# A change to a kernel

A Trainium2 kernel in raw Bass. Each change is traced through the code before it is run; then its result is given, and at the end why.

## The inputs

From the reference program:

~~~python
kernel_name = 'mk_audio_tower_d1_tok_audfeat1024_r4_69e794'
~~~

The reference program's inputs, by name, type and shape:

~~~text
x: float32 [32, 750, 256]
L0_tok_h0: float32 [8]
L0_attn_Wk: float32 [256, 256]
L0_attn_Wr: float32 [256, 256]
L0_attn_Wo: float32 [256, 256]
L0_attn_time_decay: float32 [256]
L0_attn_time_first: float32 [256]
L0_ffn_router_w: float32 [256, 8]
L0_ffn_router_b: float32 [8]
L0_ffn_W1: float32 [8, 256, 1024]
L0_ffn_b1: float32 [8, 1024]
L0_ffn_W2: float32 [8, 1024, 256]
L0_ffn_b2: float32 [8, 256]
~~~

## The kernel

This version passes the check below. Parts that the changes do not touch are left out, as marked.

~~~python
from contextlib import ExitStack
import concourse.bass as bass
from concourse import mybir
ALU = mybir.AluOpType
ACT = mybir.ActivationFunctionType
F32 = mybir.dt.float32
F32R = mybir.dt.float32r
BF16 = mybir.dt.bfloat16
I32 = mybir.dt.int32
U32 = mybir.dt.uint32
AX = mybir.AxisListType
P = 128
B, T_IN, C = 32, 750, 256
TAPS = 8
T_MID = (T_IN + TAPS - 1) // 2
T = (T_MID + TAPS - 1) // 2
LEFT = TAPS - 2
NTOK = B * T
PAIRS = B // 2
HC = C // P
SEQ = 2 * HC
TP = T + 1
REST = T - P
K_FIRST = (4 * (P - 1) + 4) // P
# ... lines 25 to 29 left out
PAIR_TOK = 2 * T
E, FF = 8, 1024
FC = FF // P
TS = 384
R = TS // P
NT = (2 * NTOK + E * (TS - 1)) // TS
MAXT = NTOK // TS
REG = NTOK + TS
NC = NT + 1
ROW = C + 3
LIST = E * REG + TS
NOGRP = E * REG // R
WROW = 2 * FF + FC * C + FC
W2AT, B1AT = 2 * FF, 2 * FF + FC * C
# ... lines 44 to 49 stand in the diff
ROW1, ROW2 = BAND1 + 2 * (KM - 1), BAND2 + KM - 1
class Pair:
    def __init__(self, g, s):
        self.g, self.s = g, s
    def at(self, per_pair, more=0):
        return self.g * (2 * per_pair) + (per_pair * self.s + more)
    def first(self):
        return isinstance(self.g, int) and self.g == 0 and self.s == 0
    def last(self):
        return isinstance(self.g, int) and 2 * self.g + self.s == PAIRS - 1
    def slot_at(self, per_use, more=0):
        return self.g * per_use + more
# ... lines 62 to 64 left out
        def sb(name, shape, dt=F32):
            return ctx.enter_context(nc.sbuf_tensor(name, shape, dt))
# ... lines 67 to 80 left out
            body(*(Pair(n + (ahead - 1 - (lag + 1 - s) // 2), (s - lag) % 2) for lag in range(STEPS)))
    for i in range(until, PAIRS + STEPS - 1):
        body(*pairs(i))
def tokens_to_experts(nc, x, taps, taps_down, wkT, wrT, woT, decay, first, rw, rb, out, rows, lists, tables):
    ctx = ExitStack()
    def sb(name, shape, dt=F32):
        return ctx.enter_context(nc.sbuf_tensor(name, shape, dt))
    def ps(name, n=1):
        return ctx.enter_context(nc.psum_tensor(name, [P, 512 * n], F32))
    def sem(name):
        return ctx.enter_context(nc.semaphore(name))
    with ctx:
# ... lines 93 to 99 stand in the diff
        ident = tables.ident
        before, ones = sb("before", [P, P], BF16), sb("ones", [P, P], BF16)
        filt = sb("filt", [P, K_FIRST, P])
        filt_rest = sb("filt_rest", [P, K_REST, 2, P])
        eid_i, eid = sb("eid_i", [P, E], I32), sb("eid", [P, E])
        reg_i = sb("reg_i", [P, E], I32)
# ... lines 106 to 111 stand in the diff
        st1, st2 = sb("st1", [P, 3, 6]), sb("st2", [P, 3, 6])
        mv1, mv2 = sb("mv1", [P, 3, 2]), sb("mv2", [P, 3, 2])
        ve1, rs1, mr1, nb1 = (sb(n, [P, 3]) for n in ("ve1", "rs1", "mr1", "nb1"))
        ve2, rs2, mr2, nb2 = (sb(n, [P, 3]) for n in ("ve2", "rs2", "mr2", "nb2"))
        xn = sb("xn", [P, 3, C])
        xnT = sb("xnT", [P, HC, PAIR_TOK])
        kpad = sb("kpad", [P, 2, SEQ, TP])
# ... lines 119 to 131 stand in the diff
        x2T = sb("x2T", [P, HC, 3 * P])
        lg, eq, cand, oh1, lg2, cand2, oh2, place, pl1 = (
            sb(n, [P, 3, E]) for n in ("lg", "eq", "cand", "oh1", "lg2", "cand2", "oh2", "place", "pl1"))
        sel = sb("sel", [P, 3, E], BF16)
        m1, m2, i1, i2, dm, ed, ed1 = (sb(n, [P, 3]) for n in ("m1", "m2", "i1", "i2", "dm", "ed", "ed1"))
        slots, tid = sb("slots", [P, 2, 6], U32), sb("tid", [P, 2, 3], U32)
        jcol_i, jcol, lim_i, part_i, part = tables.jcol_i, tables.jcol, tables.lim_i, tables.part_i, tables.part
        ej, table, e_no = tables.ej, tables.table, eid
        cnt, nts, ends_t, start_t, onesE = (sb(n, [P, E]) for n in ("cnt", "nts", "ends_t", "start_t", "onesE"))
        grp_e = sb("grp_e", [P, E])
        more = sb("more", [P, E, MAXT])
        past, oh, pick = (sb(n, [P, NC, E]) for n in ("past", "oh", "pick"))
        ecl, grp, live, idx_f = (sb(n, [P, NC]) for n in ("ecl", "grp", "live", "idx_f"))
        conv_ps, wo_ps, kr_ps = ps("conv_ps", 2), ps("wo_ps", 2), [ps("kr_ps0"), ps("kr_ps1")]
        tp_ps, cnt_ps = ps("tp_ps"), ps("cnt_ps")
        x2_ps = tp_ps[:, 0:3 * P], wo_ps[:, 512:512 + 3 * P]
        lg_ps = cnt_ps[:, 0:24].rearrange("p (t e) -> p t e", e=E)
        rank_ps, tot_ps = cnt_ps[:, 32:56], cnt_ps[:, 64:72]
        params, loaded, tok_next = sem("params"), sem("loaded"), sem("tok_next")
        stats_seen, slots_seen, sp_seen, act_seen = sem("stats_seen"), sem("slots_seen"), sem("sp_seen"), sem("act_seen")
# ... lines 152 to 157 stand in the diff
        listed = [sem("listed0"), sem("listed1")]
        zeroed = sem("zeroed")
        conv_done, h_taken = sem("conv_done"), sem("h_taken")
        ln1, ln2 = sem("ln1"), sem("ln2")
# ... lines 162 to 172 stand in the diff
        @block.sync
        def _(sp):
            for dst, src, step in ((band1, taps, 2), (band2, taps_down, 1)):
                sp.dma_start(dst[0:KM, :], bass.AP(src.tensor, src.offset, [[step, KM], [1, dst.shape[1]]])).then_inc(bands, 16)
            sp.dma_start(dec[:, :], decay).then_inc(params, 16)
            sp.dma_start(u[:, :], first).then_inc(params, 16)
            def end_of_waits():
                sp.sem_inc(sp_seen, 1)
            def load(q):
                if not isinstance(q.g, int) or q.g:
                    sp.wait_ge(conv_done, q.at(1, -1))
                    end_of_waits()
# ... lines 185 to 189 left out
            for dst, src in ((wk, wkT), (wr, wrT), (wo, woT), (rws, rw)):
                sp.dma_start(dst[:, :, :], src.rearrange("(k p) n -> p k n", p=P)).then_inc(loaded, 16)
            sp.dma_start(rbs[:, :], rb.rearrange("(a k) -> a k", a=1).partition_broadcast(P)).then_inc(loaded, 16)
            load(Pair(0, 1))
            sp.wait_ge(pads, 2)
# ... lines 195 to 198 left out
            def put(q, dst, src, done):
                seq = dst[bass.ds(q.at(PAIR_TOK), PAIR_TOK), :].rearrange("(b t) c -> b t c", b=2)
                sp.dma_start(seq[:, 0:P, :].rearrange("b t c -> t b c"), src[:, q.s, 0:2, :]).then_inc(done[q.s], 16)
                for b in range(2):
                    sp.dma_start(seq[b, P:T, :], src[b * REST:(b + 1) * REST, q.s, 2, :]).then_inc(done[q.s], 16)
            def body(p0, p1, p2, p3, p4):
                if p3:
                    sp.wait_ge(ln2, p3.at(N_LN2, 1))
                    end_of_waits()
                    put(p3, out, h1, h1_stored)
                if p4:
                    sp.wait_ge(route, p4.at(N_ROUTE, 21))
                    end_of_waits()
                    put(p4, rows, xs, rows_stored)
                if p0 and not (isinstance(p0.g, int) and p0.g == PAIRS // 2 - 1):
                    load(Pair(p0.g + 1, p0.s))
# ... lines 215 to 221 left out
        def _(pool):
            pool.iota(diag[:, :], [[1, P]], base=0, channel_multiplier=-1).then_inc(iotas, 1)
            pool.iota(eid_i[:, :], [[1, E]], base=0, channel_multiplier=0).then_inc(iotas, 1)
            pool.iota(reg_i[:, :], [[REG, E]], base=0, channel_multiplier=0).then_inc(iotas, 1)
            pool.iota(tok_i[:, 0:2], [[T, 2]], base=0, channel_multiplier=1).then_inc(iotas, 1)
            pool.iota(tok_i[:, 2:4], [[P - REST, 2]], base=P, channel_multiplier=1).then_inc(iotas, 1)
            pool.iota(jcol_i[:, :], [[1, NC]], base=0, channel_multiplier=0).then_inc(iotas, 1)
            pool.iota(lim_i[:, :], [[TS, MAXT]], base=0, channel_multiplier=0).then_inc(iotas, 1)
            pool.iota(part_i[:, 0:R], [[1, R]], base=0, channel_multiplier=R).then_inc(iotas, 1)
            pool.iota(part_i[:, R:R + 1], [[0, 1]], base=0, channel_multiplier=1).then_inc(iotas, 1)
            pool.memset(zrow[:, :], 0.0).then_inc(pads, 1)
            pool.memset(nobody[:, :], NTOK).then_inc(pads, 1)
# ... lines 234 to 242 stand in the diff
                pool.wait_ge(done, q.at(N_RSTD))
                pool.tensor_tensor(ve[:, :], mv[:, :, 1], c_eps[:, :], ALU.add).then_inc(done, 1)
                pool.wait_ge(done, q.at(N_RSTD, 1))
                pool.tensor_tensor(rs[:, :], ve[:, :], c_pow[:, :], ALU.pow).then_inc(done, 1)
                pool.wait_ge(done, q.at(N_RSTD, 2))
                pool.tensor_tensor(mr[:, :], mv[:, :, 0], rs[:, :], ALU.mult).then_inc(done, 1)
                pool.wait_ge(done, q.at(N_RSTD, 3))
# ... lines 250 to 265 stand in the diff
                if p4:
                    pool.wait_ge(route, p4.at(N_ROUTE, 24))
                    pool.sem_inc(slots_seen, 1)
                    for c in range(6):
                        pool.indirect_dma_start(lists, bass.IndirectOffsetOnAxis(slots[:, p4.s, c:c + 1], 0),
                                                tid[:, p4.s, c % 3:c % 3 + 1], None).then_inc(listed[p4.s], 16)
            pool.wait_ge(zeroed, 48)
            rounds(pool, body)
        @block.scalar
# ... lines 275 to 305 stand in the diff
                    act.wait_ge(conv_done, p0.at(1, 1))
                    act.sem_inc(act_seen, 1)
                    act.activation(h[:, bass.ds(p0.at(3), 3), :], conv_ps[:, 0:3 * C].rearrange("p (t c) -> p t c", c=C),
                                   ACT.Copy).then_inc(h_taken, 1)
                if p4:
                    act.wait_ge(route, p4.at(N_ROUTE, 14))
                    act.activation(ed[:, :], dm[:, :], ACT.Exp).then_inc(gate_exp, 1)
                def kr(j):
                    k = j % 2
                    dst = (kpad[:, p1.s, 2 * k:2 * k + 2, 1:TP], v[:, p1.s, 2 * k:2 * k + 2, :])[j // 2]
                    act.wait_ge(kr_done, p1.at(4, j + 1))
                    act.activation(dst, kr_ps[k][:, 0:PAIR_TOK].rearrange("p (b t) -> p b t", b=2), ACT.Copy).then_inc(kr_taken, 1)
# ... lines 318 to 320 left out
                if p3:
                    act.wait_ge(rstd2, p3.at(N_RSTD, N_RSTD))
                    act.wait_ge(rows_stored[p3.s], p3.slot_at(48))
                    for t in range(3):
                        act.activation(xs[:, p3.s, t, 0:C], h1[:, p3.s, t, :], ACT.Identity,
                                       bias=nb2[:, t:t + 1], scale=rs2[:, t:t + 1]).then_inc(xn2_ready, 1)
                for k in range(HC):
                    if p3:
                        act.wait_ge(lg_done, p3.at(1))
                        act.wait_ge(t2T_done, p3.at(HC, k + 1))
                        act.activation(x2T[:, k, :], x2_ps[k], ACT.Copy).then_inc(t2T_taken, 1)
                    if p0 and k == 1:
                        act.wait_ge(rstd1, p0.at(N_RSTD, N_RSTD))
                        act.wait_ge(t1_done, p0.at(HC))
                        act.sem_inc(act_seen, 1)
                        for t in range(3):
                            act.activation(xn[:, t, :], tile_of_h(p0, t), ACT.Identity,
                                           bias=nb1[:, t:t + 1], scale=rs1[:, t:t + 1]).then_inc(xn_ready, 1)
# ... lines 339 to 349 stand in the diff
            pe.wait_ge(bands, 32)
            mats = []
            for s, start in enumerate(STARTS):
                o, n = (0, P) if s < K_FIRST else (P, REST)
                dst = conv_ps[:, s * P:(s + 1) * P] if s < K_FIRST else conv_ps[:, 512 + (s - K_FIRST) * REST:512 + (s - K_FIRST + 1) * REST]
                for q in range(NKM):
                    a = P + start - 2 * KM * q + LEFT
                    if 0 < a < BAND1 - P:
                        b = 2 * KM + 2 * o - KM * q
                        mats.append((dst, band1[0:KM, a:a + P], band2[0:KM, b:b + 2 * n:2], s))
            for i, (dst, lhs, rhs, s) in enumerate(mats):
                last = pe.matmul(dst, lhs, rhs, start=i == 0 or mats[i - 1][3] != s, stop=i == len(mats) - 1 or mats[i + 1][3] != s)
            last.then_inc(filt_done, 1)
            pe.wait_ge(ready, 3)
            pe.wait_ge(consts, 4)
            def transposes(src, dst, done, k, by_sequence):
                for t in range(3):
                    o = dst[:, t * P:(t + 1) * P]
                    if by_sequence:
                        o = dst[:, t * T:t * T + P] if t < 2 else dst[:, 0:PAIR_TOK].rearrange("p (b t) -> p b t", b=2)[:, :, P:T]
                    last = pe.transpose(o, src[:, t, k * P:(k + 1) * P], ident[:, :])
                last.then_inc(done, 1)
            def conv_first(q):
                pe.wait_ge(x_loaded[q.s], q.slot_at(64, 64))
                pe.wait_ge(h_taken, q.at(1))
                for b in range(2):
                    for s in range(K_FIRST):
                        pe.matmul(conv_ps[:, b * C:(b + 1) * C], filt[:, s, :], xin[:, q.s, b, s, :],
                                  start=s == 0, stop=s == K_FIRST - 1)
            def conv_rest(q):
                for b in range(2):
                    for s in range(K_REST):
                        last = pe.matmul(conv_ps[:, 2 * C:3 * C], filt_rest[:, s, b, :], xin[:, q.s, b, K_FIRST + s, :],
# ... lines 383 to 389 stand in the diff
                        last = pe.matmul(wo_ps[:, t * C:(t + 1) * C], oT[:, k, t * P:(t + 1) * P], wo[:, k, :], start=k == 0, stop=k == HC - 1)
                last.then_inc(wo_done, 1)
            def kr(q, j):
                pe.wait_ge(kr_taken, q.at(4, max(0, j - 1)))
                m = j % 2
                for k in range(HC):
                    last = pe.matmul(kr_ps[m][:, 0:PAIR_TOK], (wk, wr)[j // 2][:, k, m * P:(m + 1) * P], xnT[:, k, :],
                                     start=k == 0, stop=k == HC - 1)
                last.then_inc(kr_done, 1)
            def body(p0, p1, p2, p3, p4):
                if p0:
                    conv_first(p0)
                if p1:
                    pe.wait_ge(xn_ready, p1.at(3, 3))
                    pe.wait_ge(kr_taken, p1.at(4))
                    for k in range(HC):
                        transposes(xn, kr_ps[k], t1_done, k, True)
                if p3:
                    project(p3)
                if p0:
                    conv_rest(p0)
# ... lines 411 to 420 left out
                if p3:
                    pe.wait_ge(xn2_ready, p3.at(3, 3))
                    pe.wait_ge(ln2, p3.at(N_LN2, 1))
                    pe.wait_ge(t2T_taken, p3.at(HC))
                    for k in range(HC):
                        transposes(xs[:, p3.s], x2_ps[k], t2T_done, k, False)
                if p1:
                    kr(p1, 3)
                if p3:
                    pe.wait_ge(t2T_taken, p3.at(HC, HC))
                    pe.wait_ge(route, p3.at(N_ROUTE))
# ... lines 432 to 436 left out
            def ranks(q):
                pe.wait_ge(route, q.at(N_ROUTE, 13))
                flat = sel[:, :, :].rearrange("p t e -> p (t e)")
                pe.matmul(rank_ps[:, 2 * E:3 * E], ones[:, :], flat[:, 0:E], start=True, stop=False, skip_group_check=True)
                pe.matmul(rank_ps[:, E:3 * E], ones[:, :], flat[:, 0:2 * E], start=False, stop=False, skip_group_check=True)
                pe.matmul(rank_ps, before[:, :], flat, start=False, stop=True, skip_group_check=True)
# ... lines 443 to 447 left out
        def _(dve):
            dve.wait_ge(iotas, 5)
            dve.tensor_scalar(ident[:, :], diag[:, :], 0.0, None, ALU.is_equal).then_inc(consts, 1)
            dve.tensor_scalar(before[:, :], diag[:, :], 0.0, None, ALU.is_gt).then_inc(consts, 1)
            dve.memset(ones[:, :], 1.0).then_inc(consts, 1)
            dve.memset(wseq[:, :, :], 0.0).then_inc(consts, 1)
            dve.memset(filt_rest[:, :, :, :], 0.0).then_inc(consts, 1)
            dve.tensor_copy(eid[:, :], eid_i[:, :]).then_inc(consts, 1)
            dve.tensor_copy(ends[:, :], reg_i[:, :]).then_inc(consts, 1)
            dve.tensor_copy(tok[:, 0:2], tok_i[:, 0:2]).then_inc(consts, 1)
            dve.tensor_copy(tok[0:REST, 2:3], tok_i[0:REST, 2:3]).then_inc(consts, 1)
            dve.wait_ge(consts, 9)
# ... lines 460 to 480 stand in the diff
                dve.wait_ge(done, q.at(n, at))
                dve.sem_inc(stats_seen, 1)
                for t in range(3):
                    dve.bn_aggr(mv[:, t, :], st[:, t, :]).then_inc(done, 1)
            def flat(a):
                return a[:, :, :].rearrange("p a t -> p (a t)")
            def body(p0, p1, p2, p3, p4):
                def route_to(k):
                    if p4:
                        while routed[0] < k:
                            router[routed[0]](p4)
                            routed[0] += 1
# ... lines 493 to 584 stand in the diff
                return a.unsqueeze(1).to_broadcast([P, 3, E])
            def route_step(ins):
                ins.then_inc(route, 1)
            def after(q, k):
                dve.wait_ge(route, q.at(N_ROUTE, k))
            def logits(q):
                dve.wait_ge(lg_done, q.at(1, 1))
                after(q, 0)
                route_step(dve.tensor_tensor(lg[:, :, :], lg_ps, over_t(rbs[:, :]), ALU.add))
            def best(q):
                after(q, 1)
# ... lines 596 to 599 left out
            def best_numbers(q):
                after(q, 3)
                route_step(dve.scalar_tensor_tensor(out=cand[:, :, :], in0=eq[:, :, :], scalar=-float(E), in1=over_t(eid[:, :]),
                                                    op0=ALU.mult, op1=ALU.add))
# ... lines 604 to 609 left out
            def other_logits(q):
                after(q, 6)
                route_step(dve.scalar_tensor_tensor(out=lg2[:, :, :], in0=oh1[:, :, :], scalar=-3e38, in1=lg[:, :, :],
                                                    op0=ALU.mult, op1=ALU.add))
# ... lines 614 to 619 left out
            def second_numbers(q):
                after(q, 9)
                route_step(dve.scalar_tensor_tensor(out=cand2[:, :, :], in0=eq[:, :, :], scalar=-float(E), in1=over_t(eid[:, :]),
                                                    op0=ALU.mult, op1=ALU.add))
# ... lines 624 to 629 left out
            def selected(q):
                after(q, 12)
                route_step(dve.tensor_tensor(sel[:, :, :], oh1[:, :, :], oh2[:, :, :], ALU.add))
            def difference(q):
                route_step(dve.tensor_tensor(dm[:, :], m2[:, :], m1[:, :], ALU.subtract))
            def first_expert(q):
                dve.wait_ge(rows_stored[q.s], q.slot_at(48))
                route_step(dve.tensor_scalar(xs[:, q.s, :, C + 2], i1[:, :], float(E), None, ALU.add))
# ... lines 638 to 641 left out
            def gate_sum(q):
                dve.wait_ge(gate_exp, q.at(1, 1))
                route_step(dve.tensor_scalar(ed1[:, :], ed[:, :], 1.0, None, ALU.add))
            def places(q):
                dve.wait_ge(rank_done, q.at(1, 1))
                route_step(dve.tensor_tensor(place[:, :, :], rank_ps.rearrange("p (t e) -> p t e", e=E), over_t(ends[:, :]), ALU.add))
# ... lines 648 to 650 left out
            def first_places(q):
                after(q, 18)
                route_step(dve.tensor_tensor(pl1[:, :, :], place[:, :, :], oh1[:, :, :], ALU.mult))
            def second_gate(q):
                after(q, 19)
                route_step(dve.tensor_tensor(xs[:, q.s, :, C + 1], ed[:, :], xs[:, q.s, :, C], ALU.mult))
            def second_places(q):
                route_step(dve.tensor_tensor(lg2[:, :, :], place[:, :, :], oh2[:, :, :], ALU.mult))
            def first_place(q):
                after(q, 20)
                with nc.allow_low_precision("whole numbers"):
                    route_step(dve.tensor_reduce(slots[:, q.s, 0:3], pl1[:, :, :], AX.X, ALU.add))
            def second_place(q):
                after(q, 22)
                with nc.allow_low_precision("whole numbers"):
                    route_step(dve.tensor_reduce(slots[:, q.s, 3:6], lg2[:, :, :], AX.X, ALU.add))
            def new_ends(q):
                route_step(dve.tensor_tensor(ends[:, :], tot_ps, ends[:, :], ALU.add))
                after(q, 16)
                dve.tensor_scalar(tok[:, :], tok[:, :], float(PAIR_TOK), None, ALU.add).then_inc(tok_next, 1)
# ... lines 671 to 673 left out
            assert len(router) == N_ROUTE
            rounds(dve, body)
            dve.wait_ge(route, N_ROUTE * PAIRS)
# ... lines 677 to 690 left out
            step(dve.scalar_tensor_tensor(out=cnt[:, :], in0=e_no[:, :], scalar=-float(REG), in1=ends[:, :], op0=ALU.mult, op1=ALU.add))
            step(dve.tensor_tensor(more[:, :, :], cnt[:, :].unsqueeze(2).to_broadcast([P, E, MAXT]),
                                   lim_i[:, :].unsqueeze(1).to_broadcast([P, E, MAXT]), ALU.is_gt))
            step(dve.tensor_reduce(nts[:, :], more[:, :, :], AX.X, ALU.add))
            step(dve.tensor_tensor_scan(ends_t[:, :], onesE[:, :], nts[:, :], 0.0, ALU.mult, ALU.add))
            step(dve.tensor_tensor(start_t[:, :], ends_t[:, :], nts[:, :], ALU.subtract))
            step(dve.tensor_scalar(grp_e[:, :], e_no[:, :], float(REG // R), None, ALU.mult))
            step(dve.scalar_tensor_tensor(out=grp_e[:, :], in0=start_t[:, :], scalar=-float(P), in1=grp_e[:, :], op0=ALU.mult, op1=ALU.add))
            step(dve.tensor_tensor(past[:, :, :], over_experts(jcol[:, :]), over_tiles(ends_t[:, :]), ALU.is_ge))
            step(dve.tensor_reduce(ej[:, :], past[:, :, :], AX.X, ALU.add))
            step(dve.tensor_tensor(oh[:, :, :], over_tiles(e_no[:, :]), over_experts(ej[:, :]), ALU.is_equal))
            step(dve.tensor_tensor(pick[:, :, :], oh[:, :, :], over_tiles(grp_e[:, :]), ALU.mult))
            step(dve.tensor_reduce(grp[:, :], pick[:, :, :], AX.X, ALU.add))
            step(dve.scalar_tensor_tensor(out=grp[:, :], in0=jcol[:, :], scalar=float(P), in1=grp[:, :], op0=ALU.mult, op1=ALU.add))
            step(dve.tensor_scalar(live[:, :], ej[:, :], float(E), None, ALU.is_lt))
            step(dve.tensor_scalar(idx_f[:, :], grp[:, :], part[:, R:R + 1], -float(NOGRP), ALU.add, ALU.add))
            step(dve.tensor_tensor(idx_f[:, :], idx_f[:, :], live[:, :], ALU.mult))
            step(dve.tensor_scalar(table[:, :, 1], idx_f[:, :], float(NOGRP), None, ALU.add))
            step(dve.tensor_scalar(ecl[:, :], ej[:, :], float(E - 1), None, ALU.min))
            step(dve.tensor_copy(table[:, :, 2], ecl[:, :]))
            step(dve.tensor_scalar(table[:, :, 0], ecl[:, :], float(P), part[:, R:R + 1], ALU.mult, ALU.add))
# ... lines 712 to 721 left out
def experts(nc, ew, b2, out, rows, lists, tables):
    ctx = ExitStack()
    def sb(name, shape, dt=F32):
        return ctx.enter_context(nc.sbuf_tensor(name, shape, dt))
    def ps(name):
        return ctx.enter_context(nc.psum_tensor(name, [P, 512], F32))
    def sem(name):
        return ctx.enter_context(nc.semaphore(name))
    with ctx:
# ... lines 731 to 745 left out
        idx_ready, waits_over = sem("idx_ready"), sem("waits_over")
        w_in, tid_in, x_in, b2_in, y_sent = ([sem(f"{n}{s}") for s in range(2)] for n in ("w_in", "tid_in", "x_in", "b2_in", "y_sent"))
        xt_done, xhi_done, xlo_done = sem("xt_done"), sem("xhi_done"), sem("xlo_done")
        whi_done, wlo_done, b1_done = sem("whi_done"), sem("wlo_done"), sem("b1_done")
        hp_done, hid_done, hhi_done, hlo_done = sem("hp_done"), sem("hid_done"), sem("hhi_done"), sem("hlo_done")
        acc_done, y_taken, y_ready, marks = sem("acc_done"), sem("y_taken"), sem("y_ready"), sem("marks")
# ... lines 752 to 760 left out
        def _(pool):
            groups = lists.rearrange("(g r) a -> g (r a)", r=R)
            def end_of_waits():
                pool.sem_inc(waits_over, 1)
# ... lines 765 to 803 left out
            def send(j):
# ... lines 805 to 808 left out
                for r in range(R):
                    pool.indirect_dma_start(out[:, :], bass.IndirectOffsetOnAxis(dest[:, j.s, r:r + 1], 0),
                                            yout[:, j.s, r, :], None, compute_op=ALU.add).then_inc(y_sent[j.s], 16)
# ... lines 812 to 820 left out
        def _(act):
# ... lines 822 to 832 left out
            def gated(j):
                for r in range(R):
# ... lines 835 to 837 left out
                    act.activation(yout[:, j.s, r, :], ysum[:, j.s, r, :], ACT.Copy, scale=gate[:, j.s, r:r + 1]).then_inc(y_ready, 1)
            def body(j, more=True):
                n = nxt(j)
                for c in range(FC):
# ... lines 842 to 847 left out
                    act.activation(hid[:, c % 2, :], hp[c % 2][:, 0:TS], ACT.Relu, bias=b1[:, j.s, c:c + 1]).then_inc(hid_done, 1)
# ... lines 849 to 861 left out
        def _(pe):
# ... lines 863 to 878 left out
            def down(j, c):
# ... lines 880 to 883 left out
                for r in range(R):
                    for n, (h_, w_) in enumerate(((hhi, whi), (hhi, wlo), (hlo, whi))):
# ... lines 886 to 910 left out
        def _(dve):
            def indices(j):
                dve.tensor_copy(idx[:, j.s, :].unsqueeze(1), table[:, bass.ds(j.at(1), 1), :]).then_inc(idx_ready, 1)
            def w_low(j, k):
                a = slice(k * PIECE, (k + 1) * PIECE)
                dve.wait_ge(whi_done, j.at(FC, k + 1))
                dve.tensor_tensor(wlo[:, j.s, a], raw[:, j.s, a], whi[:, j.s, a].bitcast(F32), ALU.subtract).then_inc(wlo_done, 1)
            def x_low(j, k):
                dve.wait_ge(xhi_done, j.at(HC, k + 1))
                dve.tensor_tensor(xlo[:, j.s, k, :], xt[k][:, 0:TS], xhi[:, j.s, k, :].bitcast(F32), ALU.subtract).then_inc(xlo_done, 1)
            def bias(j):
                dve.tensor_copy(b1[:, j.s, :], raw[:, j.s, B1AT:WROW]).then_inc(b1_done, 1)
            def mark(j):
# ... lines 924 to 929 left out
                dve.scalar_tensor_tensor(out=tk[:, :], in0=tid[:, j.s, :], scalar=-float(NTOK), in1=part[:, 0:R],
                                         op0=ALU.add, op1=ALU.subtract).then_inc(marks, 1)
                dve.scalar_tensor_tensor(out=gA[:, :], in0=xg[:, j.s, :, C + 2], scalar=e_j, in1=xg[:, j.s, :, C],
                                         op0=ALU.is_equal, op1=ALU.mult).then_inc(marks, 1)
                dve.scalar_tensor_tensor(out=gB[:, :], in0=xg[:, j.s, :, C + 2], scalar=e_j, in1=xg[:, j.s, :, C + 1],
                                         op0=ALU.not_equal, op1=ALU.mult).then_inc(marks, 1)
                after(1)
                dve.scalar_tensor_tensor(out=tk2[:, :], in0=tid[:, j.s, :], scalar=float(NTOK), in1=tk[:, :],
                                         op0=ALU.is_lt, op1=ALU.mult).then_inc(marks, 1)
                after(3)
                dve.tensor_tensor(gate[:, j.s, :], gA[:, :], gB[:, :], ALU.add).then_inc(marks, 1)
                after(4)
                dve.scalar_tensor_tensor(out=dest[:, j.s, :], in0=tk2[:, :], scalar=float(NTOK), in1=part[:, 0:R],
                                         op0=ALU.add, op1=ALU.add).then_inc(marks, 1)
            def first():
# ... lines 945 to 947 left out
                bias(Pair(0, 0))
# ... lines 949 to 953 left out
            def body(j, more=True):
                n = nxt(j)
                for c in range(FC):
# ... lines 957 to 963 left out
                    dve.tensor_tensor(hlo[:, c % 4, :], hid[:, c % 2, :], hhi[:, c % 4, :].bitcast(F32), ALU.subtract).then_inc(hlo_done, 1)
                    if more:
                        if c == 0:
                            dve.wait_ge(w_in[n.s], n.slot_at(16, 16))
                            bias(n)
# ... lines 969 to 984 left out
                for r in range(R):
                    dve.tensor_tensor(ysum[:, j.s, r, :], acc[r][:, 0:C], b2s[:, j.s, :], ALU.add).then_inc(y_taken, 1)
# ... lines 987 to 994 left out
def kernel(x, L0_tok_h0, L0_attn_Wk, L0_attn_Wr, L0_attn_Wo, L0_attn_time_decay, L0_attn_time_first,
# ... lines 996 to 1004 left out
    ins = {
        "x": arr(x),
        "taps": np.pad(arr(L0_tok_h0), (TAP0, ROW1 - TAP0 - TAPS)),
        "taps_down": np.pad(arr(L0_tok_h0)[::-1], (TAPR - TAPS + 1, ROW2 - TAPR - 1)),
        "wkT": arr(L0_attn_Wk).T, "wrT": arr(L0_attn_Wr).T, "woT": arr(L0_attn_Wo).T,
        "decay": arr(L0_attn_time_decay).reshape(HC, P).T, "first": arr(L0_attn_time_first).reshape(HC, P).T,
# ... lines 1011 to 1021 left out
    return r.results[0]["out_rows"][0:NTOK].reshape(B, T, C)
~~~

## The check

Each version is built for the chip and then run in the instruction-level simulator with its race detector on. The run must end, and the outputs must be finite and agree with the reference within bounds. A version can fail by a data race, a semaphore race, a deadlock, NaN or inf, wrong values, a read of memory that it has not written, or a refusal by the build. The simulator fills memory that was never written with NaN and refuses most reads of bytes that still belong to an earlier tile.

## Change 1, to the kernel above

~~~diff
--- before.py
+++ after.py
@@ -44,6 +44,8 @@
 NEG = -1e38
 EPS = 1e-5
 EMAX = 2.0 ** 54
+CAP = 2.0 ** 55
+SEED = 2.0 ** -26
 BAND1, BAND2 = 2 * P + 2 * KM + LEFT, 4 * KM + 2 * T
 TAP0 = P + 2 * (KM - 1)
 TAPR = LEFT + KM - 1 + 2 * KM
@@ -93,7 +95,7 @@
         wk, wr, wo = sb("wk", [P, HC, C]), sb("wr", [P, HC, C]), sb("wo", [P, HC, C])
         rws, rbs = sb("rws", [P, HC, E]), sb("rbs", [P, E])
         dec, u = sb("dec", [P, HC]), sb("u", [P, HC])
-        w, uw, nuw = sb("w", [P, HC]), sb("uw", [P, HC]), sb("nuw", [P, HC])
+        w, nw = sb("w", [P, HC]), sb("nw", [P, HC])
         wseq = sb("wseq", [P, SEQ, TP])
         diag = sb("diag", [P, P], I32)
         band1, band2 = sb("band1", [P, BAND1]), sb("band2", [P, BAND2])
@@ -106,6 +108,7 @@
         ends = sb("region_ends", [P, E])
         tok_i, tok = sb("tok_i", [P, 4], I32), sb("tok", [P, 3])
         c_eps, c_pow, c_neg = sb("c_eps", [P, 3]), sb("c_pow", [P, 3]), sb("c_neg", [P, 3])
+        c_seed = sb("c_seed", [P, SEQ, 1])
         zrow, nobody = sb("zrow", [P, R * C]), sb("nobody", [P, LIST // P], U32)
         xin = sb("xin", [P, 2, 2, NKI, C])
         h = sb("h", [P, 3 * PAIRS, C])
@@ -119,13 +122,14 @@
         v, er = sb("v", [P, 2, SEQ, T]), sb("er", [P, SEQ * T])
         pp = sb("pp", [P, SEQ, TP])
         dl = sb("dl", [P, SEQ, T])
-        up_s, dn_s = sb("up_s", [P, SEQ, T]), sb("dn_s", [P, SEQ, T])
-        e1s, e2s, e2sv = sb("e1s", [P, SEQ, TP]), sb("e2s", [P, SEQ, TP]), sb("e2sv", [P, SEQ, TP])
-        e1y, e2y = sb("e1y", [P, SEQ, T]), sb("e2y", [P, SEQ, T])
+        dist = sb("dist", [P, 2, SEQ, T])
+        es, e2sv = sb("es", [P, 2, SEQ, TP]), sb("e2sv", [P, SEQ, TP])
+        e1s, e2s = es[:, 0], es[:, 1]
+        ey = sb("ey", [P, SEQ, T])
         sa, sb_ = sb("sa", [P, SEQ, TP]), sb("sbb", [P, SEQ, TP])
-        t1, t2, t3 = (sb(n, [P, SEQ, T]) for n in ("t1", "t2", "t3"))
-        num, den, dsg = (sb(n, [P, SEQ * T]) for n in ("num", "den", "dsg"))
-        lnd, inv = sb("lnd", [P, SEQ * T]), sb("inv", [P, SEQ * T])
+        t2, num = sb("t2", [P, SEQ, T]), sb("num", [P, SEQ * T])
+        div = sb("div", [P, 2, SEQ * T])
+        lnd, inv = sb("lnd", [P, 2, SEQ * T]), sb("inv", [P, 2, SEQ * T])
         oT = sb("oT", [P, HC, 3 * P])
         h1 = sb("h1", [P, 2, 3, C])
         xs = sb("xs", [P, 2, 3, ROW])
@@ -152,6 +156,7 @@
         tab = sem("tab")
         iotas, consts, bands, filt_done, ready = sem("iotas"), sem("consts"), sem("bands"), sem("filt_done"), sem("ready")
         setup_act, pads = sem("setup_act"), sem("pads")
+        seeded = sem("seeded")
         x_loaded = [sem("x_loaded0"), sem("x_loaded1")]
         h1_stored = [sem("h1_stored0"), sem("h1_stored1")]
         rows_stored = [sem("rows_stored0"), sem("rows_stored1")]
@@ -162,11 +167,11 @@
         rstd1, rstd2 = sem("rstd1"), sem("rstd2")
         xn_ready, t1_done, t1_taken = sem("xn_ready"), sem("t1_done"), sem("t1_taken")
         kr_done, kr_taken, er_ready = sem("kr_done"), sem("kr_taken"), sem("er_ready")
-        diffs, clamped, exps, state, t2_done, t3_done = sem("diffs"), sem("clamped"), sem("exps"), sem("state"), sem("t2_done"), sem("t3_done")
+        diffs, clamped, exps, state = sem("diffs"), sem("clamped"), sem("exps"), sem("state")
         inv_ready, o_ready, wo_done = sem("inv_ready"), sem("o_ready"), sem("wo_done")
         xn2_ready, t2T_done, t2T_taken = sem("xn2_ready"), sem("t2T_done"), sem("t2T_taken")
         lg_done, route, gate_exp, rank_done = sem("lg_done"), sem("route"), sem("gate_exp"), sem("rank_done")
-        N_LN1, N_LN2, N_DIFF, N_STATE, N_ROUTE, N_RSTD = 6, 7, 5, 8, 25, 4
+        N_LN1, N_LN2, N_DIFF, N_EXP, N_STATE, N_OUT, N_ROUTE, N_RSTD = 6, 7, 2, 3, 7, 3, 25, 4
         def tile_of_h(q, t):
             return h[:, bass.ds(q.at(3, t), 1), :].rearrange("p a c -> p (a c)")
         block = ctx.enter_context(nc.Block())
@@ -234,10 +239,10 @@
             pool.memset(c_eps[:, :], EPS).then_inc(pads, 1)
             pool.memset(c_pow[:, :], -0.5).then_inc(pads, 1)
             pool.memset(c_neg[:, :], -1.0).then_inc(pads, 1)
-            pool.memset(kpad[:, :, :, 0:1], NEG).then_inc(pads, 1)
-            for pad in (e1s, e2s, e2sv):
-                pool.memset(pad[:, :, 0:1], 0.0).then_inc(pads, 1)
-            pool.wait_ge(pads, 9)
+            pool.memset(es[:, 0, :, 0:1], 0.0).then_inc(pads, 1)
+            pool.memset(es[:, 1, :, 0:1], SEED).then_inc(pads, 1)
+            pool.memset(c_seed[:, :, :], SEED).then_inc(pads, 1)
+            pool.wait_ge(pads, 8)
             def rstd(q, stats, n, mv, ve, rs, mr, nb, done):
                 pool.wait_ge(stats, q.at(n, n))
                 pool.wait_ge(done, q.at(N_RSTD))
@@ -250,16 +255,13 @@
                 pool.tensor_tensor(nb[:, :], mr[:, :], c_neg[:, :], ALU.mult).then_inc(done, 1)
             def body(p0, p1, p2, p3, p4):
                 if p2:
-                    pool.wait_ge(exps, p2.at(4, 3))
+                    pool.wait_ge(kr_taken, p2.at(4, 2))
+                    pool.tensor_tensor(kpad[:, p2.s, :, 0:1], kpad[:, p2.s, :, 1:2], kpad[:, p2.s, :, 1:2], ALU.max).then_inc(seeded, 1)
                     pool.wait_ge(kr_taken, p2.at(4, 4))
                     pool.wait_ge(state, p2.at(N_STATE))
-                    pool.tensor_tensor(t2[:, :, :], e2y[:, :, :], v[:, p2.s], ALU.mult).then_inc(t2_done, 1)
+                    pool.tensor_tensor(e2sv[:, :, 0:1], v[:, p2.s, :, 0:1], c_seed[:, :, :], ALU.mult).then_inc(seeded, 1)
                 if p3:
                     rstd(p3, ln2, N_LN2, mv2, ve2, rs2, mr2, nb2, rstd2)
-                if p2:
-                    pool.wait_ge(exps, p2.at(4, 4))
-                    pool.wait_ge(state, p2.at(N_STATE, 2))
-                    pool.tensor_tensor(t3[:, :, :], e1y[:, :, :], sb_[:, :, 0:T], ALU.mult).then_inc(t3_done, 1)
                 if p0:
                     pool.wait_ge(xn_ready, p0.at(3))
                     rstd(p0, ln1, N_LN1, mv1, ve1, rs1, mr1, nb1, rstd1)
@@ -275,31 +277,27 @@
         def _(act):
             act.preload_act_table_set("natural_log_exp_and_others")
             act.wait_ge(params, 32)
-            act.activation(w[:, :], dec[:, :], ACT.Exp).then_inc(setup_act, 1)
-            act.wait_ge(consts, 13)
+            act.activation(nw[:, :], dec[:, :], ACT.Exp).then_inc(setup_act, 1)
+            act.wait_ge(consts, 11)
             def body(p0, p1, p2, p3, p4):
                 if p2:
                     act.wait_ge(state, p2.at(N_STATE))
-                    act.wait_ge(t3_done, p2.at(1))
-                    for k in range(HC):
-                        act.wait_ge(diffs, p2.at(N_DIFF, 2 + k))
-                        a = slice(2 * k, 2 * k + 2)
-                        act.activation(up_s[:, a, :], dl[:, a, :], ACT.Relu, bias=nuw[:, k:k + 1]).then_inc(clamped, 1)
-                    act.wait_ge(diffs, p2.at(N_DIFF, 5))
-                    act.activation(e2s[:, :, 1:TP], dn_s[:, :, :], ACT.Exp).then_inc(exps, 1)
-                    act.wait_ge(clamped, p2.at(4, 2))
-                    act.activation(e1s[:, :, 1:TP], up_s[:, :, :], ACT.Exp, scale=-1.0).then_inc(exps, 1)
+                    act.wait_ge(diffs, p2.at(N_DIFF, 2))
+                    for n, (sign, bias) in enumerate(((1.0, nw), (-1.0, w))):
+                        for k in range(HC):
+                            a = slice(2 * k, 2 * k + 2)
+                            act.activation(dist[:, n, a, :], dl[:, a, :], ACT.Relu, bias=bias[:, k:k + 1], scale=sign).then_inc(clamped, 1)
+                    act.wait_ge(clamped, p2.at(4, 4))
+                    act.activation(es[:, :, :, 1:TP], dist[:, :, :, :], ACT.Exp, scale=-1.0).then_inc(exps, 1)
                 if p1:
                     act.wait_ge(kr_done, p1.at(4))
                     for k in range(HC):
                         act.wait_ge(t1_done, p1.at(HC, k + 1))
                         act.activation(xnT[:, k, :], kr_ps[k][:, 0:PAIR_TOK], ACT.Copy).then_inc(t1_taken, 1)
                 if p2:
-                    for sign, dst in ((-1.0, e2y), (1.0, e1y)):
-                        act.activation(dst[:, :, :], dl[:, :, :], ACT.Relu, scale=sign).then_inc(clamped, 1)
-                    for k, dst in enumerate((e2y, e1y)):
-                        act.wait_ge(clamped, p2.at(4, k + 3))
-                        act.activation(dst[:, :, :], dst[:, :, :], ACT.Exp, scale=-1.0).then_inc(exps, 1)
+                    for k in range(HC):
+                        a = slice(2 * k, 2 * k + 2)
+                        act.activation(ey[:, a, :], dl[:, a, :], ACT.Exp, bias=u[:, k:k + 1]).then_inc(exps, 1)
                     act.wait_ge(kr_taken, p2.at(4, 4))
                     act.activation(er[:, :], v[:, p2.s].rearrange("p a t -> p (a t)"), ACT.Exp, scale=-1.0).then_inc(er_ready, 1)
                 if p0:
@@ -339,11 +337,11 @@
                     if p1:
                         kr(2 + k)
                 if p2:
-                    act.wait_ge(state, p2.at(N_STATE, 8))
-                    act.activation(lnd[:, :], dsg[:, :], ACT.Ln).then_inc(inv_ready, 1)
+                    act.wait_ge(state, p2.at(N_STATE, 7))
+                    act.activation(lnd[:, :, :], div[:, :, :], ACT.Ln).then_inc(inv_ready, 1)
                     act.wait_ge(inv_ready, p2.at(2, 1))
-                    act.wait_ge(o_ready, p2.at(2))
-                    act.activation(inv[:, :], lnd[:, :], ACT.Exp, scale=-1.0).then_inc(inv_ready, 1)
+                    act.wait_ge(o_ready, p2.at(N_OUT))
+                    act.activation(inv[:, :, :], lnd[:, :, :], ACT.Exp, scale=-1.0).then_inc(inv_ready, 1)
             rounds(act, body)
         @block.tensor
         def _(pe):
@@ -383,7 +381,7 @@
                                          start=b == 0 and s == 0, stop=b == 1 and s == K_REST - 1)
                 last.then_inc(conv_done, 1)
             def project(q):
-                pe.wait_ge(o_ready, q.at(2, 2))
+                pe.wait_ge(o_ready, q.at(N_OUT, 3))
                 pe.wait_ge(ln2, q.at(N_LN2))
                 for t in range(3):
                     for k in range(HC):
@@ -460,22 +458,19 @@
             dve.tensor_scalar(tok[REST:P, 2:3], tok_i[REST:P, 2:3], float(T - REST), None, ALU.add).then_inc(consts, 1)
             dve.wait_ge(params, 32)
             dve.wait_ge(setup_act, 1)
-            dve.tensor_scalar(w[:, :], w[:, :], -1.0, None, ALU.mult).then_inc(consts, 1)
-            dve.wait_ge(consts, 11)
-            dve.tensor_tensor(uw[:, :], u[:, :], w[:, :], ALU.add).then_inc(consts, 1)
-            dve.wait_ge(consts, 12)
-            dve.tensor_scalar(nuw[:, :], uw[:, :], -1.0, None, ALU.mult).then_inc(consts, 1)
+            dve.tensor_scalar(w[:, :], nw[:, :], -1.0, None, ALU.mult).then_inc(consts, 1)
             dve.wait_ge(filt_done, 1)
             dve.tensor_copy(filt[:, :, :], conv_ps[:, 0:K_FIRST * P].rearrange("p (s t) -> p s t", t=P)).then_inc(ready, 1)
             rest = conv_ps[:, 512:512 + K_REST * REST].rearrange("p (s t) -> p s t", t=REST)
             for b in range(2):
                 dve.tensor_copy(filt_rest[:, :, b, b * REST:(b + 1) * REST], rest).then_inc(ready, 1)
+            dve.wait_ge(consts, 11)
             for k in range(HC):
                 dve.tensor_scalar(wseq[:, 2 * k:2 * k + 2, :], wseq[:, 2 * k:2 * k + 2, :], w[:, k:k + 1], None, ALU.add).then_inc(consts, 1)
-            dve.wait_ge(consts, 15)
+            dve.wait_ge(consts, 13)
             dve.memset(wseq[:, :, 0:1], -3e38).then_inc(consts, 1)
-            dve.wait_ge(consts, 16)
-            dve.wait_ge(pads, 9)
+            dve.wait_ge(consts, 14)
+            dve.wait_ge(pads, 8)
             dve.wait_ge(loaded, 16 * 5)
             def aggregate(q, st, mv, n, at, done):
                 dve.wait_ge(done, q.at(n, at))
@@ -493,92 +488,83 @@
                 routed = [0]
                 if p2:
                     dve.wait_ge(kr_taken, p2.at(4, 2))
+                    dve.wait_ge(seeded, p2.at(2, 1))
                     dve.wait_ge(diffs, p2.at(N_DIFF))
                     dve.tensor_tensor_scan(flat(pp), flat(wseq), kpad[:, p2.s].rearrange("p a t -> p (a t)"), NEG,
                                            ALU.add, ALU.max).then_inc(diffs, 1)
                 route_to(1)
                 if p2:
                     dve.wait_ge(clamped, p2.at(4))
-                    for k in range(HC):
-                        dve.wait_ge(diffs, p2.at(N_DIFF, 1))
-                        a = slice(2 * k, 2 * k + 2)
-                        dve.scalar_tensor_tensor(out=dl[:, a, :], in0=kpad[:, p2.s, a, 1:TP], scalar=u[:, k:k + 1], in1=pp[:, a, 0:T],
-                                                 op0=ALU.add, op1=ALU.subtract).then_inc(diffs, 1)
-                        route_to(2 + k)
-                if p2:
-                    dve.wait_ge(exps, p2.at(4))
-                    for k in range(HC):
-                        dve.wait_ge(diffs, p2.at(N_DIFF, 2 + k))
-                        a = slice(2 * k, 2 * k + 2)
-                        dve.tensor_scalar(dn_s[:, a, :], dl[:, a, :], uw[:, k:k + 1], 0.0, ALU.subtract, ALU.min).then_inc(diffs, 1)
-                        route_to(4 + k)
+                    dve.wait_ge(exps, p2.at(N_EXP))
+                    dve.wait_ge(diffs, p2.at(N_DIFF, 1))
+                    dve.tensor_tensor(dl[:, :, :], kpad[:, p2.s, :, 1:TP], pp[:, :, 0:T], ALU.subtract).then_inc(diffs, 1)
+                route_to(2)
                 if p3:
                     dve.wait_ge(inv_ready, p3.at(2, 2))
                     dve.wait_ge(wo_done, p3.at(1))
+                    dve.tensor_tensor(num[:, :], num[:, :], inv[:, 0, :], ALU.mult).then_inc(o_ready, 1)
+                    route_to(4)
+                    dve.wait_ge(o_ready, p3.at(N_OUT, 1))
                     for n, (a, o) in enumerate(((slice(0, P), oT[:, :, 0:2 * P]), (slice(P, T), oT[:, :, 2 * P:3 * P]))):
                         dve.tensor_tensor(o.rearrange("p k (b t) -> p k b t", b=2), *(
-                            i[:, :].rearrange("p (k b t) -> p k b t", k=HC, b=2)[:, :, :, a] for i in (num, inv)),
+                            i.rearrange("p (k b t) -> p k b t", k=HC, b=2)[:, :, :, a] for i in (num[:, :], inv[:, 1, :])),
                             ALU.mult).then_inc(o_ready, 1)
-                        route_to(6 + n)
-                route_to(8)
+                        route_to(5 + n)
+                route_to(7)
+                if p0:
+                    dve.wait_ge(h_taken, p0.at(1, 1))
+                    dve.wait_ge(ln1, p0.at(N_LN1))
+                    dve.sem_inc(stats_seen, 1)
+                    for t in range(3):
+                        dve.bn_stats(st1[:, t, :], tile_of_h(p0, t)).then_inc(ln1, 1)
+                        route_to(8 + t)
+                    dve.wait_ge(rstd1, p0.at(N_RSTD))
+                    aggregate(p0, st1, mv1, N_LN1, 3, ln1)
+                route_to(11)
                 if p2:
-                    dve.wait_ge(exps, p2.at(4, 1))
+                    dve.wait_ge(exps, p2.at(N_EXP, 1))
                     dve.wait_ge(kr_taken, p2.at(4, 4))
                     dve.wait_ge(state, p2.at(N_STATE))
                     dve.tensor_tensor(e2sv[:, :, 1:TP], e2s[:, :, 1:TP], v[:, p2.s], ALU.mult).then_inc(state, 1)
-                route_to(9)
-                if p2:
-                    dve.wait_ge(exps, p2.at(4, 2))
-                    dve.wait_ge(t3_done, p2.at(1))
-                    dve.tensor_tensor_scan(flat(sb_), flat(e1s), flat(e2s), 0.0, ALU.mult, ALU.add).then_inc(state, 1)
-                    route_to(10)
+                    route_to(12)
+                    dve.tensor_tensor_scan(flat(sb_), e1s.rearrange("p a t -> p (a t)"), e2s.rearrange("p a t -> p (a t)"), 0.0,
+                                           ALU.mult, ALU.add).then_inc(state, 1)
+                    route_to(13)
                     dve.wait_ge(state, p2.at(N_STATE, 1))
-                    dve.tensor_tensor_scan(flat(sa), flat(e1s), flat(e2sv), 0.0, ALU.mult, ALU.add).then_inc(state, 1)
-                route_to(11)
+                    dve.wait_ge(seeded, p2.at(2, 2))
+                    dve.tensor_tensor_scan(flat(sa), e1s.rearrange("p a t -> p (a t)"), flat(e2sv), 0.0, ALU.mult, ALU.add).then_inc(state, 1)
+                route_to(14)
                 if p3:
                     dve.wait_ge(wo_done, p3.at(1, 1))
                     dve.wait_ge(h1_stored[p3.s], p3.slot_at(48))
                     dve.wait_ge(xn2_ready, p3.at(3))
                     dve.tensor_tensor(h1[:, p3.s], wo_ps[:, 0:3 * C].rearrange("p (t c) -> p t c", c=C),
                                       h[:, bass.ds(p3.at(3), 3), :], ALU.add).then_inc(ln2, 1)
-                    route_to(12)
+                    route_to(15)
                     dve.wait_ge(ln2, p3.at(N_LN2, 1))
                     dve.wait_ge(rstd2, p3.at(N_RSTD))
                     for t in range(3):
                         dve.bn_stats(st2[:, t, :], h1[:, p3.s, t, :]).then_inc(ln2, 1)
-                        route_to(13 + t)
+                        route_to(16 + t)
                     aggregate(p3, st2, mv2, N_LN2, 4, ln2)
                 route_to(18)
                 if p2:
-                    dve.wait_ge(exps, p2.at(4, 4))
-                    dve.wait_ge(state, p2.at(N_STATE, 3))
-                    dve.tensor_tensor(t1[:, :, :], e1y[:, :, :], sa[:, :, 0:T], ALU.mult).then_inc(state, 1)
-                if p0:
-                    dve.wait_ge(h_taken, p0.at(1, 1))
-                    dve.wait_ge(ln1, p0.at(N_LN1))
-                    dve.sem_inc(stats_seen, 1)
-                    for t in range(3):
-                        dve.bn_stats(st1[:, t, :], tile_of_h(p0, t)).then_inc(ln1, 1)
-                        route_to(19 + t)
-                    dve.wait_ge(rstd1, p0.at(N_RSTD))
-                    aggregate(p0, st1, mv1, N_LN1, 3, ln1)
-                route_to(22)
-                if p2:
-                    dve.wait_ge(t2_done, p2.at(1, 1))
+                    dve.wait_ge(exps, p2.at(N_EXP, 3))
+                    dve.scalar_tensor_tensor(out=t2[:, :, :], in0=ey[:, :, :], scalar=CAP, in1=v[:, p2.s],
+                                             op0=ALU.min, op1=ALU.mult).then_inc(state, 1)
+                    route_to(20)
+                    dve.wait_ge(inv_ready, p2.at(2))
+                    dve.wait_ge(state, p2.at(N_STATE, 2))
+                    dve.scalar_tensor_tensor(out=div[:, 0, :].rearrange("p (a t) -> p a t", t=T), in0=ey[:, :, :], scalar=CAP,
+                                             in1=sb_[:, :, 0:T], op0=ALU.min, op1=ALU.add).then_inc(state, 1)
+                    route_to(22)
                     dve.wait_ge(state, p2.at(N_STATE, 4))
-                    dve.wait_ge(o_ready, p2.at(2))
-                    dve.tensor_tensor(num[:, :], flat(t1), flat(t2), ALU.add).then_inc(state, 1)
+                    dve.wait_ge(o_ready, p2.at(N_OUT))
+                    dve.tensor_tensor(num[:, :].rearrange("p (a t) -> p a t", t=T), t2[:, :, :], sa[:, :, 0:T], ALU.add).then_inc(state, 1)
+                    route_to(23)
                     dve.wait_ge(er_ready, p2.at(1, 1))
-                    dve.tensor_scalar(er[:, :], er[:, :], EMAX, 1.0, ALU.min, ALU.add).then_inc(state, 1)
-                    route_to(23)
+                    dve.tensor_scalar(div[:, 1, :], er[:, :], EMAX, 1.0, ALU.min, ALU.add).then_inc(state, 1)
                 route_to(N_ROUTE)
-                if p2:
-                    dve.wait_ge(t3_done, p2.at(1, 1))
-                    dve.wait_ge(exps, p2.at(4, 3))
-                    dve.tensor_tensor(den[:, :], flat(t3), flat(e2y), ALU.add).then_inc(state, 1)
-                    dve.wait_ge(state, p2.at(N_STATE, 7))
-                    dve.wait_ge(inv_ready, p2.at(2))
-                    dve.tensor_tensor(dsg[:, :], den[:, :], er[:, :], ALU.mult).then_inc(state, 1)
             def over_e(a):
                 return a.unsqueeze(2).to_broadcast([P, 3, E])
             def over_t(a):
~~~

### Trace

1. Hunks in order.
- Constants `CAP` and `SEED` are added. `uw`/`nuw` go and `nw` comes.
- Buffers: `c_seed` is new. `dist` replaces `up_s`/`dn_s`, `es` holds `e1s`/`e2s`, and `ey` replaces `e1y`/`e2y`. `t1`, `t3`, `den` and `dsg` go, `div` is new, and `lnd`/`inv` double.
- Semaphores: `seeded` is added; `t2_done`/`t3_done` are removed. Counts become N_DIFF 2, N_EXP 3, N_STATE 7, N_OUT 3.
- Pool: new pads, two seed operations per pair, no `t2`/`t3` products.
- ACT: four Relu into `dist`, one Exp into `es`, two Exp into `ey`, Ln/Exp over two halves.
- PE: `project` waits for the third `o_ready`.
- DVE: setup renumbered, main body rewritten, `ln1` work moved ahead of the scans, route points moved.

2. Does the new algebra match? With `kpad` column 0 equal to k0 and `wseq` column 0 at -3e38, the scan resets to pp[0]=k0 for each of 4 sequences. The initial -1e38-3e38 may overflow downward, but the max with k0 is finite. Then dl[t]=k_t-pp[t], and pp[t+1]=max(pp[t]+w,k_t). Old-state decay is exp(-relu(dl-w)), which is `bias=nw, scale=1`. New-term weight is exp(-relu(w-dl)), which is `bias=w, scale=-1`. Output weight is exp(u+dl), which is `ey`. All three agree.

3. Does the seed bend the result? sb[0]=2^-26 and sa[0]=v0·2^-26. At t=0 the ratio is (ey·v0+s·v0)/(ey+s)=v0. At t=1 the e2 factor is 1 because pp[1]=k0, so the ghost is 1.5e-8 beside 1. Later maxima keep some term near weight one. `CAP` at 2^55 acts only when u+dl exceeds 38, where the ratio is v anyway. The sigmoid half is separate: num·(1/div0)·(1/div1), equal to the old product. div1 is at most 2^54+1, so Ln inputs stay about as large as in the old code.

4. Setup counts. `consts` reaches 9, then 10 with the last `tok` part, then 11 with `w`. DVE waits 11 before using `w` as a scalar, the two adds make 13, and the memset makes 14: each wait matches. ACT waits 11, so `w` is complete. Its own `nw` is complete too, since DVE computed `w` after `setup_act` 1. Pool pads: zrow, nobody, three constants, two `es` columns, `c_seed` = 8, and both changed waits say 8.

5. Per-pair counts.
- `diffs`: scan, dl = 2.
- `clamped`: 2×2 = 4.
- `exps`: 1+2 = 3.
- `state`: e2sv, sb, sa, t2, div0, num, div1 = 7; ACT Ln waits for 7.
- `o_ready`: in-place multiply plus two = 3; PE waits for 3.
- `seeded`: 2.

For pair 0 the waits are `seeded` 1 and 2, for pair 7 they are 15 and 16, and for pair 15 they are 31 and 32.

6. Is column 0 of `kpad` safe? Pool waits `kr_taken` at 4n+2, after ACT wrote both halves of columns 1:TP. Could Pool overwrite it under the scan of pair n-2? ACT issued kr for pair n only after `act.wait_ge(diffs, p2.at(N_DIFF, 2))` for pair n-1, which comes after the scan of n-2. The reader has `dve.wait_ge(seeded, p2.at(2, 1))`. Pool's read of column 1 is followed by `seeded`, the scan, `diffs`, and only then the next ACT write.

7. Column 0 of `e2sv`: Pool waits `kr_taken` 4n+4 (v complete) and `state` 7n, which includes the previous sa scan. DVE writes columns 1:TP perhaps at the same time, but those are other bytes. The sa scan waits `seeded` 2n+2 and `state` 1. The sb scan needs `exps` 1, already waited for on the same queue.

8. Reuse of the rest.
- `dl`: DVE waits `exps` and `clamped` of all earlier pairs.
- `dist`, `es`, `ey`, `er`: ACT starts with `state` 7n, after all DVE readers; the `dist` reader is covered since e2sv waited for `exps` 1.
- `dist` read-after-write: `clamped` 4.
- `div`: both writes follow `inv_ready` 2n, so the earlier Ln is over.
- `lnd`: ACT waits for `state` 7 of this pair, which follows that same wait.
- `inv`: `o_ready` 3n precedes the write.
- `num`: the write waits `o_ready` 3n. The in-place multiply waits for `inv_ready`, after ACT saw `state` 7, and the oT products wait `o_ready` 1.
- `t2` and `sa`: num waits `state` 4, and rewriting comes after `state` 7n.
- `v`: it is now read late by t2, but ACT rewrites the slot for n+2 only after waiting 7(n+1), the state of pair n complete.

Same-engine reads after writes, where the Trainium skill demands a semaphore, all have one.

9. Can the reordered DVE hang? In a middle body, DVE finishes scan and dl from older work, then `o_ready` for p3 from the earlier `inv_ready`. PE can then project and run `conv_rest(p0)`. ACT reaches `h_taken` for p0 before its `route` 14 wait, so the early `ln1` block is served. `rstd1` at 4·p0 is from the previous body. DVE then reaches route 14 after sa, whose `seeded` 2 comes from Pool before `rstd(p3)`. ACT passes with `gate_exp`.

10. Route steps inside the `st2` loop now go to 18 before `aggregate`. `places` needs `rank_done`. If PE ran `ranks(p4)` after `xn2_ready` of p3 there would be a cycle through `ln2`. The call is in left-out lines, but PE's printed tail between `xn2_ready` and the wait on `route, p3.at(N_ROUTE)` has no `ranks`, and that route wait itself needs `rank_done`. The call therefore lies earlier, ahead of `xn2_ready`. It needs route 13, already reached. `kr(p1, 2)` needs only one `kr_taken`; ACT supplies that from left-out lines 318–320 or later. The printed `kr(2 + k)` and PE's `kr(p1, 3)` show j=0,1 are taken before them. No cycle appears.

11. First and last trips: with only p0 present, `ln1` needs conv and Pool only. In the drain, p2/p3 blocks lack p0, and the Pool seeds depend on past ACT work. `rounds` calls the same body on each engine.

12. Legality. Pool operands are all SBUF, so the ban on PSUM is not touched. DVE's new operations use two SBUF inputs from partition 0 with immediates, and `es[:, 0]` is contiguous for the flat scan. The 4-D `es` write has three free dimensions, of which the outer two merge. With T=192, SEQ·T is 768 words, 3072 bytes; `ey` saves 3072, `t1`/`t3` save 6144, and `lnd`/`inv` add 6144, so space shrinks. Ln and Exp stay in one table set.

13. Weighing. No count, reuse or new operand came out wrong. The riskiest new access is Pool's per-pair write of `e2sv[:, :, 0:1]` beside DVE's writes to the other columns. It is closed by `state` 7n before and `dve.wait_ge(seeded, p2.at(2, 2))` after. Residual doubt lies in the unseen route order and in numerical closeness for expert selection. The forecast is a pass.

Verdict before the run: it passes the check (chance of passing: 85 in 100).

### Result

The version was refused by the build.

~~~text
AssertionError: tensor_tensor on nc.gpsimd: max with in0 dt.float32, in1 dt.float32 and out dt.float32 has no Pool-engine datapath: with a floating-point out the Pool engine runs only pow, or add, subtract and mult on floating-point inputs (neuron-cc: NCC_IBIR766 "the Pool engine only supports pow/add/subtract/mult for float TensorTensor", or NCC_IXCG966 / NCC_IXCG083 when in0 is a 32- or 64-bit integer); use nc.vector.tensor_tensor
  line 226, in tokens_to_experts: @block.gpsimd
  line 275, in _: rounds(pool, body)
  line 80, in rounds: body(*pairs(i))
  line 259, in body: pool.tensor_tensor(kpad[:, p2.s, :, 0:1], kpad[:, p2.s, :, 1:2], kpad[:, p2.s, :, 1:2], ALU.max).then_inc(seeded, 1)
~~~

## Trying a fix

The build refuses a `tensor_tensor` on `nc.gpsimd` with `max`, `in0`, `in1` and the output all float32: with a floating-point output the Pool engine runs only pow, add, subtract and mult. Line 259 is the new seed line, whose operator is `ALU.max`; both inputs are `kpad[:, p2.s, :, 1:2]`, so the maximum serves only as a copy of column 1 into column 0. The change set this off by replacing the constant pad with a value per pair. A repair that keeps the handshake has to supply the same value from Pool with the same increment of `seeded`, so that 2 per pair still holds. A Pool `tensor_copy` does that; moving the work to DVE would alter the handshake. The other printed Pool `tensor_tensor` lines use `add`, `pow` and `mult`, the `e2sv` seed included, so none needs mending.

~~~diff
--- before.py
+++ after.py
@@ -257,5 +257,5 @@
                 if p2:
                     pool.wait_ge(kr_taken, p2.at(4, 2))
-                    pool.tensor_tensor(kpad[:, p2.s, :, 0:1], kpad[:, p2.s, :, 1:2], kpad[:, p2.s, :, 1:2], ALU.max).then_inc(seeded, 1)
+                    pool.tensor_copy(kpad[:, p2.s, :, 0:1], kpad[:, p2.s, :, 1:2]).then_inc(seeded, 1)
                     pool.wait_ge(kr_taken, p2.at(4, 4))
                     pool.wait_ge(state, p2.at(N_STATE))
~~~

The copy has no ALU operator, reads the same column and writes the same one, and its increment keeps `seeded` at 2 per pair. The waits around it stay as they were, and no space is added. The refusal came while the program was being built, so it may have hidden a race, a deadlock in the moved route points or a numerical miss against the bounds. None shows in the printed counts, which makes a pass likely. Chance of passing: 84 in 100.

The patched version passed the check.

The pass confirms that the operator was the fault: the float `max` is gone, the copy is accepted, and the order and values hold in the simulator, though the patched version was not run on a chip. The patch cures the fault for the check and gives up no part of the change; waits and increments stay as they were. The message itself names `nc.vector.tensor_tensor` as another place, which would need the `seeded` handshake reworked.

## Why change 1 failed

What decides is the operator taken together with the dtypes, by the rule in the build's own message. The tiles are float32 because `sb` defaults to `F32`. Before the change nothing of the kind stood here: column 0 of `kpad` was filled once, by a Pool `memset` with `NEG`, and the per-pair Pool arithmetic used permitted operators. The builder objects while it traces `rounds(pool, body)`, so no wait or value of the failing version was exercised.

On a chip. The build refuses this version, so no program exists and nothing reaches a chip.

The trace in hindsight. Step 12 went wrong. It closed Pool legality with "Pool operands are all SBUF, so the ban on PSUM is not touched", which checks only where the operands lie. Step 6 handled the failing line but examined only its ordering, and never asked whether `ALU.max` is legal there. Step 13's "No count, reuse or new operand came out wrong" and the forecast rested on that.

The printed code showed the place to ask. Every other Pool `tensor_tensor` printed in the kernel uses add, mult or pow, the removed `t2` and `t3` products included, and the new line brings the only max. That pattern prompts the question; the message's rule answers it.

The recounts of `consts`, `pads`, `diffs`, `exps`, `state`, `o_ready` and `seeded` hold, and so does the SBUF sum; the patched version leaves them all as they were. Its pass showed no second fault behind the refusal. Step 11 was inexact in saying that `ln1` "needs conv and Pool only": the block also waits for `h_taken`, which ACT increments after its copy out of `conv_ps`, though this adds no cycle.

To carry over. When a change gives GpSimd a new `tensor_tensor`, check the ALU operation together with the input and output dtypes as well as the operands' memory. With a floating-point output the builder accepts only pow, or add, subtract and mult on floating-point inputs, so a max used as a copy is refused; a `tensor_copy` says the same thing and is accepted.
